# A change to a kernel

A Trainium2 kernel in raw Bass. Each change is traced through the code before it is run; then its result is given, and at the end why.

## The inputs

The reference program's inputs, by name, type and shape:

~~~text
x: float32 [32, 64, 512]
ctx_4096: float32 [32, 64, 512]
L0_xattn_wq: float32 [512, 4096]
L0_xattn_wk: float32 [512, 1024]
L0_xattn_wv: float32 [512, 1024]
L0_xattn_wo: float32 [4096, 512]
L0_ffn_W0: bfloat16 [1792, 512]
L0_ffn_bias0: bfloat16 [1792]
L0_ffn_W1: bfloat16 [512, 1792]
L0_ffn_bias1: bfloat16 [512]
L1_xattn_Wq: float32 [512, 512]
L1_xattn_Wk: float32 [512, 128]
L1_xattn_Wv: float32 [512, 128]
L1_xattn_Wo: float32 [512, 512]
L1_ffn_weight: float32 [512, 512]
L1_ffn_bias: float32 [512]
L1_ffn_centroids: float32 [64, 512]
L1_ffn_assignments: int32 [512]
~~~

## The kernel

This version passes the check below. Parts that the changes do not touch are left out, as marked.

~~~python
import math
import concourse.bass as bass
from concourse import mybir
from contextlib import ExitStack
F32 = mybir.dt.float32
F16 = mybir.dt.float16
BF16 = mybir.dt.bfloat16
U32 = mybir.dt.uint32
I32 = mybir.dt.int32
ALU = mybir.AluOpType
ACT = mybir.ActivationFunctionType
AX = mybir.AxisListType
P = 128
BATCH, SEQ, DIM = 32, 64, 512
TOKENS = BATCH * SEQ
TILES = TOKENS // P
KC = DIM // P
BLOCK = 512
BLOCKS = TOKENS // BLOCK
BT = BLOCK // P
BB = BLOCK // SEQ
GROUPS, REP = 8, 4
HEAD0 = 128
# ... lines 24 to 31 left out
WEIGHT_SCALE = 64.0
UNSCALE = 1.0 / WEIGHT_SCALE
PASSES = ((0, 0), (0, 1), (1, 0))
SCALE_STEPS = 15
SUBNORMAL = 1.5 * 2.0 ** -6
TO_GRID = 2.0 ** 20
# ... lines 38 to 44 stand in the diff
    stt = lambda o, a, c, b, op0, op1: dve.scalar_tensor_tensor(out=o, in0=a, scalar=c, in1=b, op0=op0, op1=op1)
    ops = (
        lambda: ts(clamped, amax, AMAX_MIN, None, ALU.max),
        lambda: ts(first, clamped, 1.0 / FP8_MAX, None, ALU.mult),
        lambda: ts(u(top), u(first), 0xFFFFF000, None, ALU.bitwise_and),
        lambda: tt(rest, first, top, ALU.subtract),
        lambda: stt(rem, top, -FP8_MAX, clamped, ALU.mult, ALU.add),
        lambda: stt(rem, rest, -FP8_MAX, rem, ALU.mult, ALU.add),
        lambda: stt(scale, rem, 1.0 / FP8_MAX, first, ALU.mult, ALU.add),
        lambda: tt(top, scale, first, ALU.subtract),
        lambda: dve.reciprocal(rest, scale),
        lambda: stt(rem, top, -FP8_MAX, rem, ALU.mult, ALU.add),
        lambda: tt(rem, rem, rest, ALU.mult),
        lambda: ts(top, rem, ABOVE, WIDE, ALU.is_gt, ALU.mult),
        lambda: stt(top, rem, BELOW, top, ALU.is_lt, ALU.subtract),
        lambda: ts(top, top, -NUDGE, 1.0 + NUDGE / 2, ALU.mult, ALU.add),
# ... lines 61 to 81 stand in the diff
    with stack:
        def sb(where, name, shape, dt):
            return where.enter_context(nc.sbuf_tensor(name, shape, dt))
        def pb(where, name, shape=(P, 512)):
            return where.enter_context(nc.psum_tensor(name, list(shape), F32))
        def sem(where, name):
            return where.enter_context(nc.semaphore(name))
        X = sb(stack, "X", [P, TILES, DIM], F32)
        ident = sb(stack, "ident", [P, P], F32)
        CT = sb(stack, "CT", [P, 2, KC, TOKENS], F16)
# ... lines 92 to 105 left out
        def ln_moments(dve, use, part):
            per, s, at = ln_part(use, part)
            for i in range(per):
                dve.bn_stats(bn[:, i, :], X[:, part * per + i, :]).then_inc(stat, 1)
# ... lines 110 to 116 left out
            dve.tensor_scalar(var_eps[:, s], mv[:, 0:per, 1], EPS, None, ALU.add).then_inc(var_ready, 1)
# ... lines 118 to 150 left out
        def norm_x(dve, part):
            dve.wait_ge(stats_ready, parts_before(1) + part + 1)
            for i in range(part * BT, (part + 1) * BT):
                dve.tensor_scalar(XB[:, i, :, :].rearrange("p c t -> p (c t)"), X[:, i, :], rstd[:, i:i + 1], nmr[:, i:i + 1],
                                  ALU.mult, ALU.add).then_inc(xb_done, 1)
# ... lines 156 to 166 left out
        VX, MX, QX = VW[:, 0, 0:KC, :], VW[:, 0, KC:2 * KC, :], VW[:, 1, 0:KC, :]
        x_sems = {n: sem(stack, "f0_" + n) for n in "xw_done xcut xbits xm_done xsum xq_done xqs_done".split()}
        def first_x_scalar(act):
            act.wait_ge(xstep, SCALE_STEPS)
# ... lines 171 to 173 left out
        def first_x_vector(dve):
            to_grid(dve, VX, MX, [x_sems[n] for n in ("xw_done", "xcut", "xbits", "xm_done", "xsum")], 1)
# ... lines 176 to 191 left out
        SQ, at = piece(bits16(W0T), 0, (KC, NQH), F32)
        SKV, at = piece(bits16(W0T), at, (KC, 2, HEAD0), F32)
        SO, at = piece(bits16(W0T), at, (REP, DIM), F32)
        WS1, at = piece(bits16(W0T), at, (2, 2, DIM), F16)
        WQ = sb(xt_scope, "WQ", [P, 2, KC, NQH], F16)
        WKV = sb(xt_scope, "WKV", [P, 2, KC, 2, HEAD0], F16)
# ... lines 198 to 220 left out
        SQ1, at = piece(bits16(W0T), 0, (KC, DIM), F32)
        SKV1, at = piece(bits16(W0T), at, (KC, 2, P), F32)
        SO1, at = piece(bits16(W0T), at, (REP, DIM), F32)
        ld1 = {n: sem(stack, "n1_" + n) for n in "sq_ld skv_ld so_ld".split()}
        SW, at = piece(bits16(W0T), 0, (4, DIM), F32)
        SC, at = piece(bits16(W0T), at, (DIM,), F32)
        BI, at = piece(bits16(W0T), at, (DIM,), F32)
        AS, at = piece(bits16(W0T), at, (DIM,), I32)
# ... lines 229 to 245 left out
        with ExitStack() as ph:
# ... lines 247 to 253 left out
            tp_done = sem(ph, "p0_tp_done")
# ... lines 255 to 259 left out
            def _(sp):
                for i in range(BLOCKS):
                    rows = slice(i * BLOCK, (i + 1) * BLOCK)
                    sp.dma_start(CS[:, i * BT:(i + 1) * BT, :],
                                 ctx[rows, :].rearrange("(t p) d -> p t d", p=P)).then_inc(c_ld[i], 16)
                    sp.dma_start(X[:, i * BT:(i + 1) * BT, :],
                                 x[rows, :].rearrange("(t p) d -> p t d", p=P)).then_inc(x_ld[i], 16)
# ... lines 267 to 270 left out
            def _(pool):
                pool.memset(ident[:, :], 0.0).then_inc(ident_ready, 1)
                pool.wait_ge(ident_ready, 1)
                pool.affine_select(out=ident[:, :], in_=ident[:, :], compare_op=ALU.not_equal, fill=1.0,
                                   base=0, pattern=[[-1, P]], channel_multiplier=1).then_inc(ident_ready, 1)
                for i in range(TILES):
                    pool.wait_ge(stats_ready, i // BT + 1)
                    if i >= 2:
                        pool.wait_ge(tp_done, UNITS.index((1, i - 2)) + 1)
                    pool.tensor_scalar(XN[:, i % 2, :], X[:, i, :], rstd[:, i:i + 1], nmr[:, i:i + 1],
                                       ALU.mult, ALU.add).then_inc(xn_ready, 1)
            @block.tensor
            def _(pe):
                pe.wait_ge(ident_ready, 2)
                for n, (x_too, i) in enumerate(UNITS):
# ... lines 286 to 296 left out
                    last.then_inc(tp_done, 1)
# ... lines 298 to 303 left out
            def _(act):
                for n in range(2 * TILES):
                    if n % (2 * BT) == 0:
                        ln_stats_scalar(act, 0, (n // (2 * BT),))
                    act.wait_ge(tp_done, n + 1)
                    act.activation(dst(n, 0), bank(n), ACT.Copy).then_inc(hi_done, 1)
# ... lines 310 to 312 left out
            def _(dve):
                for n in range(2 * TILES):
# ... lines 315 to 317 left out
                    dve.tensor_tensor(dst(n, 1), bank(n), dst(n, 0), ALU.subtract).then_inc(lo_done, 1)
                low_q(dve, 0)
                low_kv(dve, 0)
        attention0(nc, sb, pb, sem, X, ident, XT, CT, w0, w1, w0t, w1t, ahead_of_ffn0,
                   weights0, weight_sems0, (load_qkv, load_o), (high_q, high_kv, low_q, low_kv), piece, bits16, VW, first_x)
        xt_scope.close()
        ffn0(nc, sb, pb, sem, X, ident, ahead_of_ffn0, (xs, xr, xstep), (VX, MX, QX), x_sems, w1t, b0, b1,
             load_weights1, ln[:2])
        ffn0_scope.close()
        attention1(nc, sb, pb, sem, X, ident, CT, rstd, nmr, ln, (SQ1, SKV1, SO1), ld1, load_weights2)
        ffn1(nc, sb, pb, sem, X, ident, rstd, nmr, (ln_moments, ln_scales) + ln[1:], (SW, SC, BI, AS), ld2, out)
def attention0(nc, sb, pb, sem, X, ident, XT, CT, w0, w1, w0t_dram, w1t_dram, ahead_of_ffn0,
               weights, weight_sems, loads, splits, piece, bits16, VW, first_x):
    exp_scale = float(HEAD0) ** -0.5
    with ExitStack() as ph:
        W0T, XB, w0_ld, x_pieces, stats_x = ahead_of_ffn0
        SQ, SKV, SO, WQ, WKV, WS1 = weights
        load_qkv, load_o = loads
        high_q, high_kv, low_q, low_kv = splits
# ... lines 337 to 343 stand in the diff
        OT = sb(ph, "OT", [P, 2, REP, BLOCK], F16)
        words = bits16(XB)
        WB, at = piece(words, 0, (16, P), BF16)
        MW, at = piece(words, at, (8, P), F32)
        WS0, at = piece(words, at, (2, KC, 2 * P), F16)
        wa, ws, wr = (sb(ph, "w" + n, [P, 16], F32) for n in ("amax", "scale", "rec"))
        wtmp = sb(ph, "wtmp", [P, 5, 16], F32)
        sc = [pb(ph, f"sc{i}") for i in range(2)]
# ... lines 352 to 360 stand in the diff
        PREP = ((1, 0, 8), (2, 8, 16))
        def prepared(t, last):
            return [] if last else [(n, lo, hi) for n, (at, lo, hi) in enumerate(PREP) if at == t]
        def n_of(g, t, per, c):
            return g * (SPG * per) + (t * per + c)
        @block.sync
        def _(sp):
            with sp.Fori(0, GROUPS - 1) as g:
# ... lines 369 to 375 stand in the diff
                sp.dma_start(w0t_dram.rearrange("p (s c n) -> p s c n", s=2, c=KC)[:, :, :, bass.ds(g * 256, 256)],
                             WS0[:, :, :, :]).then_inc(S["w_st"], 16)
                sp.dma_start(w1t_dram.rearrange("p (s c n) -> p s c n", s=2, c=IC)[:, :, bass.ds(g * 2, 2), :],
                             WS1[:, :, :, :]).then_inc(S["w_st"], 16)
                sp.wait_ge(S["w_st"], g * 32 + 32)
                sp.wait_ge(S["o_lo"], g + 1)
                load_o(sp, g + 1)
            sp.wait_ge(S["qkv_lo"], 2 * GROUPS)
            sp.wait_ge(S["o_lo"], GROUPS)
# ... lines 385 to 391 stand in the diff
                    pool.wait_ge(S["wsum"], g * 2 + (n + 1))
                    pool.tensor_tensor(v, v, MW[:, 0:hi - lo, :], ALU.subtract).then_inc(S["wq_done"], 1)
                    pool.wait_ge(S["wq_done"], g * 2 + (n + 1))
                    pool.tensor_tensor(v, v, ws[:, lo:hi].unsqueeze(2).to_broadcast([P, hi - lo, P]), ALU.mult).then_inc(S["wqs_done"], 1)
            first_x[2](pool)
        @block.tensor
        def _(pe):
            def project(g, t, units):
                for u in units:
                    bank = pj[u % 2]
                    if u == 0:
                        pe.wait_ge(S["qkv_lo"], g * 2 + 2)
                    if not (isinstance(g, int) and g == 0 and t == 0 and u < 2):
                        pe.wait_ge(S["pj_lo"], n_of(g, t, 6, u - 1))
                    tokens = slice(t * BLOCK, (t + 1) * BLOCK)
                    if u < 5:
                        for n, (k, (a, b)) in enumerate([(k, ab) for ab in PASSES for k in range(KC)]):
                            w = WQ[:, a, k, u * HEAD0:(u + 1) * HEAD0] if u < 4 else WKV[:, a, k, 0, :]
                            src = XT if u < 4 else CT
                            last = pe.matmul(bank[:, :], w, src[:, b, k, tokens], start=n == 0, stop=n == 3 * KC - 1)
                    else:
                        for i in range(BT):
                            for n, (k, (a, b)) in enumerate([(k, ab) for ab in PASSES for k in range(KC)]):
                                own = slice(t * BLOCK + i * P, t * BLOCK + (i + 1) * P)
                                last = pe.matmul(bank[:, i * P:(i + 1) * P], CT[:, a, k, own], WKV[:, b, k, 1, :],
                                                 start=n == 0, stop=n == 3 * KC - 1)
                    last.then_inc(S["pj_done"], 1)
            def scores(g, t):
                pe.wait_ge(S["pj_lo"], n_of(g, t, 6, 5))
                for jp in range(2):
                    for b in range(BB):
                        for n, (qa, ka) in enumerate(PASSES):
                            last = pe.matmul(sc[jp][:, b * SEQ:(b + 1) * SEQ], QT[:, qa, b, 2 * jp:2 * jp + 2, :],
                                             KT[:, ka, b, :], start=n == 0, stop=n == 2)
                    last.then_inc(S["sc_done"], 1)
            def transpose_probs(g, t):
                pe.wait_ge(S["p_done"], n_of(g, t, 2, 2))
                for i in range(BT):
                    for jp in range(2):
                        at = (i % 2) * 256 + jp * P
                        last = pe.transpose(tv[i // 2][:, at:at + P],
# ... lines 433 to 454 stand in the diff
                        last = pe.matmul(xp[i % 2][:, :], OT[:, a, j, i * P:(i + 1) * P], WO[:, b, j, :],
                                         start=n == 0, stop=n == 3 * REP - 1)
                    last.then_inc(S["xp_done"], 1)
            def transpose_weights(g, n, lo, hi):
                pe.wait_ge(S["wqs_done"], g * 2 + (n + 1))
                for u in range(lo // 4, hi // 4):
                    pe.wait_ge(S["x_acc"], n_of(g, PREP[n][0], 4, 3 + u - lo // 4))
                    for i in range(4):
                        slot = i if u < 2 else (i % 2) * 2 + i // 2
                        last = pe.transpose(xp[u - lo // 4][:, slot * P:(slot + 1) * P], VW[:, n, 4 * u + i - lo, :], ident[:, :])
                    last.then_inc(S["wt_done"], 1)
            def group(g, last):
                for t in range(SPG):
                    nxt = (g, t + 1) if t < SPG - 1 else (g + 1, 0)
                    more = not (last and t == SPG - 1)
                    scores(g, t)
                    if more:
                        project(*nxt, range(4))
                    transpose_probs(g, t)
                    split = prepared(t - 1, last)
                    for p in split:
# ... lines 476 to 501 stand in the diff
            return WS0[:, part, :, u * P:(u + 1) * P] if u < 2 else WS1[:, part, :, (u - 2) * 256:(u - 1) * 256]
        @block.scalar
        def _(act):
            def weights_times_rec(g, n, lo, hi):
                act.wait_ge(S["wstep"], g * SCALE_STEPS + SCALE_STEPS)
                for c in range(lo, hi):
                    last = act.activation(VW[:, n, c - lo, :], WB[:, c, :], ACT.Copy, scale=wr[:, c:c + 1])
                last.then_inc(S["ww_done"], 1)
            def high_weights(g, n, lo, hi):
                for u in range(lo // 4, hi // 4):
                    act.wait_ge(S["wt_done"], g * 4 + (u + 1))
                    act.activation(w_out(0, u), w_bank(u, lo), ACT.Copy, scale=WEIGHT_SCALE).then_inc(S["wt_hi"], 1)
            def high(g, t, units):
                for u in units:
                    act.wait_ge(S["pj_done"], n_of(g, t, 6, u + 1))
                    if u < 4:
                        act.activation(QT[:, 0, :, u, :], q_bank(u), ACT.Copy, scale=UNSCALE).then_inc(S["pj_hi"], 1)
# ... lines 519 to 526 stand in the diff
                    more = not (last and t == SPG - 1)
# ... lines 528 to 537 stand in the diff
                        stats_x(act, t - 1)
                    for i in range(2):
                        act.wait_ge(S["tp_done"], n_of(g, t, 2, i + 1))
                        act.activation(PT[:, 0, 2 * i:2 * i + 2, :], tv[i][:, :].rearrange("p (i n) -> p i n", i=2),
                                       ACT.Copy).then_inc(S["tp_hi"], 1)
                    for p in prepared(t - 1, last):
# ... lines 544 to 567 stand in the diff
        @block.vector
        def _(dve):
            def low(g, t, u):
                dve.wait_ge(S["pj_hi"], n_of(g, t, 6, u + 1))
                if u < 5:
                    to = (QT[:, 1, :, u, :], QT[:, 0, :, u, :]) if u < 4 else (KT[:, 1, :, :], KT[:, 0, :, :])
# ... lines 574 to 592 stand in the diff
                    dve.scalar_tensor_tensor(out=w_out(1, u), in0=w_bank(u, lo), scalar=WEIGHT_SCALE, in1=w_out(0, u),
                                             op0=ALU.mult, op1=ALU.subtract).then_inc(S["wt_lo"], 1)
            def scores_less_max(g, t, jp):
                s3 = sc[jp][:, :].rearrange("p (b k) -> p b k", b=BB)
                dve.wait_ge(S["sc_done"], n_of(g, t, 2, jp + 1))
                dve.reduce_max(ST[:, 0, jp, :], s3, AX.X).then_inc(S["max_done"], 1)
                dve.wait_ge(S["max_done"], n_of(g, t, 2, jp + 1))
                dve.tensor_tensor(E[:, jp, :, :], s3, ST[:, 0, jp, :].unsqueeze(2).to_broadcast([P, BB, SEQ]),
                                  ALU.subtract).then_inc(S["sub_done"], 1)
            def normalise(g, t, jp):
                at = n_of(g, t, 2, jp + 1)
                dve.wait_ge(S["exp_done"], at)
                dve.reduce_sum(ST[:, 1, jp, :], E[:, jp, :, :], AX.X).then_inc(S["sum_done"], 1)
                dve.wait_ge(S["sum_done"], at)
                dve.reciprocal(ST[:, 2, jp, :], ST[:, 1, jp, :]).then_inc(S["rcp_done"], 1)
                dve.wait_ge(S["rcp_done"], at)
                dve.tensor_tensor(E[:, jp, :, :], E[:, jp, :, :], ST[:, 2, jp, :].unsqueeze(2).to_broadcast([P, BB, SEQ]),
                                  ALU.mult).then_inc(S["p_done"], 1)
            def group(g, last):
                for t in range(SPG):
                    nxt = (g, t + 1) if t < SPG - 1 else (g + 1, 0)
                    more = not (last and t == SPG - 1)
# ... lines 615 to 618 left out
                    scores_less_max(g, t, 1)
                    if more:
                        low(*nxt, 0)
                    normalise(g, t, 0)
                    if more:
                        low(*nxt, 1)
# ... lines 625 to 630 stand in the diff
                    x_ahead(1)
                    for i in range(2):
                        dve.wait_ge(S["tp_hi"], n_of(g, t, 2, i + 1))
                        dve.tensor_tensor(PT[:, 1, 2 * i:2 * i + 2, :], tv[i][:, :].rearrange("p (i n) -> p i n", i=2),
                                          PT[:, 0, 2 * i:2 * i + 2, :], ALU.subtract).then_inc(S["tp_lo"], 1)
                    for p in prepared(t - 1, last):
                        low_weights(g, *p)
# ... lines 638 to 660 stand in the diff
                                                 op0=ALU.mult, op1=ALU.add).then_inc(S["x_acc"], 1)
                        if i == 0:
# ... lines 663 to 668 stand in the diff
                low(0, 0, u)
            with dve.Fori(0, GROUPS - 1) as g:
                group(g, False)
            group(GROUPS - 1, True)
def ffn0(nc, sb, pb, sem, X, ident, ahead_of_ffn0, x_scales, x_buffers, x_sems, w1t_dram, b0, b1,
         load_weights1, ln_stats):
    with ExitStack() as ph:
# ... lines 676 to 678 left out
        W1T = sb(ph, "W1T", [P, 2, IC, DIM], F16)
# ... lines 680 to 682 left out
        VX, MX, QX = x_buffers
        XD = sb(ph, "XD", [P, 2, 2, KC, P], F16)
        DB = sb(ph, "DB", [P, 2, IC, P], BF16)
        da = sb(ph, "damax", [P, IC], F32)
        ds_, dr = (sb(ph, "d" + n, [P, 2, IC], F32) for n in ("scale", "rec"))
# ... lines 688 to 699 left out
        S = {n: sem(ph, "f0_" + n) for n in names.split()} | x_sems
# ... lines 701 to 709 left out
        def live(tile):
            return fixed(tile) is None or 0 <= fixed(tile) < TILES
# ... lines 712 to 731 left out
        def _(pe):
# ... lines 733 to 766 left out
            def step(i):
                old, nxt = ahead(i, -2), ahead(i, 1)
# ... lines 769 to 793 left out
        def _(act):
            def x_times_rec(i):
                if live(ahead(i, -1)):
                    act.wait_ge(S["xqs_done"], count(i, 1, 0))
                if fixed(i) in range(0, TILES, BT):
                    act.wait_ge(xstep, (fixed(i) // BT + 1) * SCALE_STEPS)
# ... lines 800 to 802 left out
            def d_times_rec(i):
                r = i[1] % 2
                act.wait_ge(S["dstep"], count(i, SCALE_STEPS, SCALE_STEPS))
# ... lines 806 to 810 left out
            def d_times_scale(i, ns):
                r = i[1] % 2
                for n in ns:
                    act.wait_ge(S["dq_done"], count(i, 2, n // 2 + 1))
                    for c in range(*GROUP_OF[n]):
                        if c == HALVES[1][0]:
                            act.wait_ge(S["dq_done"], count(i, 2, 2))
                        last = act.activation(VD[:, r, c, :], VD[:, r, c, :], ACT.Copy, scale=ds_[:, r, c:c + 1])
                    last.then_inc(S["dqs_done"], 1)
            def gelu(i, qs):
                for q in qs:
                    act.wait_ge(S["d_done"], count(i, 4, q + 1))
                    act.activation(DB[:, i[1] % 2, :, :].rearrange("p c t -> p (c t)")[:, q * NQ:(q + 1) * NQ],
                                   db[q][:, 0:NQ], ACT.Gelu, scale=UNSCALE).then_inc(S["gelu_done"], 1)
            def out_e(i):
                act.wait_ge(S["e_done"], count(i, 1, 1))
                if live(ahead(i, -2)):
                    act.wait_ge(S["x_done"], count(i, 1, -1))
                act.activation(EB[:, i[1] % 2, :], eb[:, :], ACT.Copy, scale=UNSCALE).then_inc(S["eb_done"], 1)
            def high_x(i):
                act.wait_ge(S["xt_done"], count(i, 1, 1))
                act.activation(XD[:, i[1] % 2, 0, :, :], xt[:, :].rearrange("p (k t) -> p k t", k=KC), ACT.Copy).then_inc(S["xt_hi"], 1)
            def high_e(i, ns):
                for n in ns:
                    a, b = GROUP_OF[n]
                    act.wait_ge(S["et_done"], count(i, 4, n + 1))
                    act.activation(DT[:, 0, a:b, :], et_bank(n), ACT.Copy).then_inc(S["et_hi"], 1)
            def step(i):
                older, old, hidden, nxt, after = (ahead(i, by) for by in (-3, -2, -1, 1, 2))
                if live(older):
                    out_e(older)
# ... lines 842 to 852 stand in the diff
                    high_x(nxt)
                if live(after):
                    x_times_rec(after)
# ... lines 856 to 862 stand in the diff
                    stats_x(act, 2)
                if fixed(i) == X3_STEPS[1]:
                    stats_x(act, 3)
                if fixed(i) in LN_STEPS:
                    stats_scalar(act, 2, LN_STEPS[fixed(i)])
            steps(act, step)
        @block.vector
        def _(dve):
            def quant_x(i):
                to_grid(dve, VX[:, :, :], MX[:, :, :],
                        [S[n] for n in ("xw_done", "xcut", "xbits", "xm_done", "xsum")], count(i, 1, 1))
            def amax_d(i, n):
# ... lines 875 to 877 left out
                dve.tensor_reduce(da[:, a:b], DB[:, r, a:b, :], AX.X, ALU.max, apply_absolute_value=True).then_inc(S["da_done"], 1)
# ... lines 879 to 885 left out
            def off_grid_d(i):
                r = i[1] % 2
                dve.wait_ge(S["dsum"], count(i, 1, 1))
                for a, b in HALVES:
                    dve.tensor_tensor(VD[:, r, a:b, :], VD[:, r, a:b, :], MD[:, a:b, :], ALU.subtract).then_inc(S["dq_done"], 1)
            def low_x(i):
                dve.wait_ge(S["xt_hi"], count(i, 1, 1))
                dve.tensor_tensor(XD[:, i[1] % 2, 1, :, :], xt[:, :].rearrange("p (k t) -> p k t", k=KC), XD[:, i[1] % 2, 0, :, :],
                                  ALU.subtract).then_inc(S["xt_lo"], 1)
            def low_e(i, ns):
                for n in ns:
                    a, b = GROUP_OF[n]
                    dve.wait_ge(S["et_hi"], count(i, 4, n + 1))
                    dve.tensor_tensor(DT[:, 1, a:b, :], et_bank(n), DT[:, 0, a:b, :], ALU.subtract).then_inc(S["et_lo"], 1)
            def step(i):
                old, hidden, nxt, after = (ahead(i, by) for by in (-2, -1, 1, 2))
                if live(old):
                    low_e(old, (0, 1))
                if live(hidden):
                    grid_d(hidden)
                    off_grid_d(hidden)
                if live(i):
                    amax_d(i, 0)
                if live(old):
# ... lines 910 to 920 stand in the diff
                    if fixed(i) == X3_STEPS[n]:
                        piece(dve, 3)
                for part in LN_STEPS.get(fixed(i), ()):
                    dve.wait_ge(S["x_done"], (part + 1) * BT)
                    stats_vector(dve, 2, (part,))
            dve.wait_ge(S["b_ld"], 32)
            dve.wait_ge(S["bias_zeroed"], 2)
            for scaled, bias in ((B0S, B0), (B1S, B1)):
                dve.tensor_scalar(scaled[0:1, :], bias[:, :], WEIGHT_SCALE, None, ALU.mult).then_inc(S["bias_ready"], 1)
            steps(dve, step)
        @block.gpsimd
        def _(pool):
            def quant_x(i):
                V, M = VX[:, :, :], MX[:, :, :]
                pool.wait_ge(S["xsum"], count(i, 1, 1))
                pool.tensor_tensor(V, V, M, ALU.subtract).then_inc(S["xq_done"], 1)
                if live(ahead(i, -1)):
                    pool.wait_ge(S["xt_lo"], count(i, 1, 0))
                pool.wait_ge(S["xq_done"], count(i, 1, 1))
                pool.tensor_tensor(QX[:, :, :], V, xs[:, nr(i), :].unsqueeze(2).to_broadcast([P, KC, P]),
                                   ALU.mult).then_inc(S["xqs_done"], 1)
            def add_x(i):
                pool.wait_ge(S["eb_done"], count(i, 1, 1))
                pool.tensor_tensor(X[:, nr(i), :], X[:, nr(i), :], EB[:, i[1] % 2, :], ALU.add).then_inc(S["x_done"], 1)
            def step(i):
                older, nxt = (ahead(i, by) for by in (-3, 1))
# ... lines 947 to 956 left out
def attention1(nc, sb, pb, sem, X, ident, CT, rstd, nmr, ln, staged, loaded, load_weights2):
    exp_scale = float(HEAD1) ** -0.5
    HALF = TILES // 2
    with ExitStack() as ph:
        QT = sb(ph, "QT1", [P, 2, BATCH, REP, SEQ], F16)
        KT = sb(ph, "KT1", [P, 2, TOKENS], F16)
        V = sb(ph, "V1", [P, 2, TILES, P], F16)
        WO = sb(ph, "WO1", [P, 2, REP, DIM], F16)
# ... lines 965 to 972 left out
        with ExitStack() as part:
            WQ = sb(part, "WQ1", [P, 2, KC, REP, GROUPS, HEAD1], F16)
            WKV = sb(part, "WKV1", [P, 2, KC, 2, P], F16)
            XT = sb(part, "XT1", [P, 2, KC, TOKENS], F16)
            SQ, SKV, SO = staged
            XN = sb(part, "XN1", [P, 2, DIM], F32)
            tp = [pb(part, f"n1_tp{i}") for i in range(2)]
            pj = [pb(part, f"n1_pj{i}") for i in range(2)]
# ... lines 981 to 985 left out
            def _(pool):
                pool.memset(mask[:, :], 1.0).then_inc(S["mask_done"], 1)
                for n, (step, base, cm) in enumerate(((-HEAD1, 0, 1), (HEAD1, HEAD1 - 1, -1))):
                    pool.wait_ge(S["mask_done"], n + 1)
                    pool.affine_select(out=mask[:, :], in_=mask[:, :], compare_op=ALU.is_ge, fill=0.0, base=base,
                                       pattern=[[step, GROUPS]], channel_multiplier=cm).then_inc(S["mask_done"], 1)
                for t in range(TILES):
                    pool.wait_ge(stats_ready, parts_before(2) + t // BT + 1)
                    if t >= 2:
                        pool.wait_ge(S["tp_done"], t - 1)
                    pool.tensor_scalar(XN[:, t % 2, :], X[:, t, :], rstd[:, t:t + 1], nmr[:, t:t + 1],
                                       ALU.mult, ALU.add).then_inc(S["xn_done"], 1)
                pool.wait_ge(S["mask_done"], 3)
                pool.wait_ge(S["pj_lo"], 5)
# ... lines 1000 to 1002 left out
            def _(pe):
                def transposes(blk):
                    for i in range(BT):
                        pe.wait_ge(S["xn_done"], blk * BT + (i + 1))
                        if not (isinstance(blk, int) and blk == 0 and i < 2):
                            pe.wait_ge(S["tp_lo"], blk * BT + (i - 1))
                        for k in range(KC):
                            last = pe.transpose(tp[i % 2][:, k * P:(k + 1) * P], XN[:, i % 2, k * P:(k + 1) * P], ident[:, :])
                        last.then_inc(S["tp_done"], 1)
# ... lines 1012 to 1056 left out
            def _(act):
# ... lines 1058 to 1061 left out
                def high(blk, units):
                    for u in units:
                        act.wait_ge(S["pj_done"], blk * 6 + (u + 1))
                        to, bank = pj_views(0, blk, u)
                        act.activation(to, bank, ACT.Copy, scale=UNSCALE).then_inc(S["pj_hi"], 1)
# ... lines 1067 to 1082 left out
            def _(dve):
                def low_x(blk, i):
                    dve.wait_ge(S["tp_hi"], blk * BT + (i + 1))
                    dve.tensor_tensor(x_out(1, blk, i), tp_bank(i), x_out(0, blk, i), ALU.subtract).then_inc(S["tp_lo"], 1)
                def low(blk, units):
                    for u in units:
                        dve.wait_ge(S["pj_hi"], blk * 6 + (u + 1))
                        to, bank = pj_views(1, blk, u)
                        dve.scalar_tensor_tensor(out=to, in0=bank, scalar=UNSCALE, in1=pj_views(0, blk, u)[0],
                                                 op0=ALU.mult, op1=ALU.subtract).then_inc(S["pj_lo"], 1)
# ... lines 1093 to 1113 left out
        with ExitStack() as part:
# ... lines 1115 to 1117 left out
            PT = sb(part, "PT1", [P, 2, 4, 2, 256], F16)
            OT = sb(part, "OT1", [P, 2, 2, REP, P], F16)
# ... lines 1120 to 1128 left out
            def n_of(p, r, per, c):
                return p * (2 * per) + (r * per + c)
# ... lines 1131 to 1164 left out
            def _(pe):
                def scores(p, r, t, us):
                    for u in us:
                        b, jp = u // 2, u % 2
# ... lines 1169 to 1187 left out
                def weigh_values(p, r, b):
                    if b == 0:
                        pe.wait_ge(S["vm_done"], n_of(p, r, 1, 1))
                        if not first(p, r):
                            pe.wait_ge(S["ot_lo"], n_of(p, r, 1, 0))
                    n = 0
                    for h in range(2):
                        pe.wait_ge(S["tp_lo"], n_of(p, r, 4, 2 * b + h + 1))
                        for q in range(2):
                            gp = 2 * h + q
                            for va, pa in PASSES:
                                last = pe.matmul(ob[:, b * 256:(b + 1) * 256], VM[:, r, va, b, gp * P:(gp + 1) * P],
                                                 PT[:, pa, 2 * b + h, q, :], start=n == 0, stop=n == 11)
                                n += 1
                    if b == 1:
                        last.then_inc(S["ot_done"], 1)
# ... lines 1204 to 1233 left out
            def o_bank():
                return ob[:, :].rearrange("p (b j t) -> p b j t", b=2, j=REP)
            def o_out(r, part_):
                return OT[:, r, part_, :, :].rearrange("p j (b t) -> p b j t", b=2)
            @block.scalar
            def _(act):
# ... lines 1240 to 1251 left out
                def high(p, r, u):
                    act.wait_ge(S["tp_done"], n_of(p, r, 4, u + 1))
                    act.activation(PT[:, 0, u, :, :], t_bank(u), ACT.Copy).then_inc(S["tp_hi"], 1)
# ... lines 1255 to 1289 left out
            def _(dve):
# ... lines 1291 to 1309 left out
                def low(p, r, u):
                    dve.wait_ge(S["tp_hi"], n_of(p, r, 4, u + 1))
                    dve.tensor_tensor(PT[:, 1, u, :, :], t_bank(u), PT[:, 0, u, :, :], ALU.subtract).then_inc(S["tp_lo"], 1)
                def low_o(p, r):
                    dve.wait_ge(S["ot_hi"], n_of(p, r, 1, 1))
                    dve.tensor_tensor(o_out(r, 1), o_bank(), o_out(r, 0), ALU.subtract).then_inc(S["ot_lo"], 1)
# ... lines 1316 to 1337 left out
def ffn1(nc, sb, pb, sem, X, ident, rstd, nmr, ln, staged, loaded, out):
# ... lines 1339 to 1341 left out
    with ExitStack() as ph:
# ... lines 1343 to 1353 left out
        cs = sb(ph, "cs", [P, 2, 4], F32)
# ... lines 1355 to 1366 left out
        S = {n: sem(ph, "f1_" + n) for n in names.split()} | loaded
# ... lines 1368 to 1380 left out
        def live(p):
            return not isinstance(p, int) or p < HALF
# ... lines 1383 to 1459 left out
        def _(act):
# ... lines 1461 to 1466 left out
            def high(p, r):
                act.wait_ge(S["tp_done"], p * 2 + (FIRST + r + 1))
                act.activation(XT[:, r, 0, :, :], x_bank(r), ACT.Copy).then_inc(S["tp_hi"], 1)
# ... lines 1470 to 1476 left out
            def step(p):
# ... lines 1478 to 1490 left out
        def _(dve):
# ... lines 1492 to 1505 left out
            def low(p, r):
                dve.wait_ge(S["tp_hi"], p * 2 + (FIRST + r + 1))
                dve.tensor_tensor(XT[:, r, 1, :, :], x_bank(r), XT[:, r, 0, :, :], ALU.subtract).then_inc(S["tp_lo"], 1)
# ... lines 1509 to 1527 left out
            def step(p):
# ... lines 1529 to 1591 left out
~~~

## The check

Each version is built for the chip and then run in the instruction-level simulator with its race detector on. The run must end, and the outputs must be finite and agree with the reference within bounds. A version can fail by a data race, a semaphore race, a deadlock, NaN or inf, wrong values, a read of memory that it has not written, or a refusal by the build. The simulator fills memory that was never written with NaN and refuses most reads of bytes that still belong to an earlier tile.

## Change 1, to the kernel above

~~~diff
--- before.py
+++ after.py
@@ -38,7 +38,7 @@
 HALF_ULP = FP8_MAX * 2.0 ** -24
 BELOW, ABOVE = -HALF_ULP / 1.75, HALF_ULP / 1.3125
 NUDGE, WIDE = 2.0 ** -18, 12.0
-def quant_scales(dve, amax, scale, rec, tmp, step, base):
+def quant_scales(dve, amax, scale, rec, tmp, step, base, part=(0, SCALE_STEPS)):
     u = lambda a: a.bitcast(U32)
     clamped, first, top, rest, rem = (tmp[:, i] for i in range(5))
     ts, tt = dve.tensor_scalar, dve.tensor_tensor
@@ -61,21 +61,23 @@
         lambda: tt(rec, rest, top, ALU.mult),
     )
     assert len(ops) == SCALE_STEPS
-    for n, op in enumerate(ops):
+    for n in range(*part):
         if n:
             dve.wait_ge(step, base + n)
-        op().then_inc(step, 1)
-def to_grid(dve, V, M, sems, at):
+        ops[n]().then_inc(step, 1)
+def to_grid(dve, V, M, sems, at, part=(0, 4)):
     w_done, cut, bits, m_done, done = sems
-    dve.wait_ge(w_done, at)
-    dve.tensor_scalar(V.bitcast(U32), V.bitcast(U32), 0xFFFFFF00, None, ALU.bitwise_and).then_inc(cut, 1)
-    dve.wait_ge(cut, at)
-    dve.tensor_scalar(M.bitcast(U32), V.bitcast(U32), 0x7F800000, 0x00400000,
-                      ALU.bitwise_and, ALU.bitwise_or).then_inc(bits, 1)
-    dve.wait_ge(bits, at)
-    dve.tensor_scalar(M, M, SUBNORMAL, TO_GRID, ALU.max, ALU.mult).then_inc(m_done, 1)
-    dve.wait_ge(m_done, at)
-    dve.tensor_tensor(V, V, M, ALU.add).then_inc(done, 1)
+    for n in range(*part):
+        dve.wait_ge(sems[n], at)
+        if n == 0:
+            dve.tensor_scalar(V.bitcast(U32), V.bitcast(U32), 0xFFFFFF00, None, ALU.bitwise_and).then_inc(cut, 1)
+        elif n == 1:
+            dve.tensor_scalar(M.bitcast(U32), V.bitcast(U32), 0x7F800000, 0x00400000,
+                              ALU.bitwise_and, ALU.bitwise_or).then_inc(bits, 1)
+        elif n == 2:
+            dve.tensor_scalar(M, M, SUBNORMAL, TO_GRID, ALU.max, ALU.mult).then_inc(m_done, 1)
+        else:
+            dve.tensor_tensor(V, V, M, ALU.add).then_inc(done, 1)
 def fused_decoder_kernel(nc, x, ctx, wq0, wk0, wv0, wo0, w0, b0, w1, b1,
                          wq1, wk1, wv1, wo1, weight, bias, centroids, assignments, out):
     stack = ExitStack()
@@ -337,7 +339,7 @@
         WO = sb(ph, "WO", [P, 2, REP, DIM], F16)
         QT = sb(ph, "QT", [P, 2, BB, REP, SEQ], F16)
         KT = sb(ph, "KT", [P, 2, BB, SEQ], F16)
-        V = sb(ph, "V", [P, 2, BT, 2, HEAD0], F16)
+        V = sb(ph, "V", [P, 2, 2, BT, HEAD0], F16)
         E = sb(ph, "E", [P, 2, BB, SEQ], F32)
         ST = sb(ph, "ST", [P, 3, 2, BB], F32)
         PT = sb(ph, "PT", [P, 2, BT, REP * SEQ], F16)
@@ -352,9 +354,9 @@
         pj = [pb(ph, f"pj{i}") for i in range(2)]
         tv = [pb(ph, f"tv{i}") for i in range(2)]
         xp = [pb(ph, f"xp{i}") for i in range(2)]
-        names = ("zeroed o_hi o_lo sc_done pj_done tp_done pv_done xp_done "
+        names = ("o_hi o_lo sc_done pj_done tp_done pv_done xp_done "
                  "exp_done pj_hi tp_hi ot_hi max_done sub_done sum_done rcp_done p_done pj_lo tp_lo ot_lo x_acc "
-                 "wb_ld wa_done wstep ww_done wcut wbits wm_done wsum wqs_done wq_done wt_done wt_hi wt_lo w_st")
+                 "wb_ld wb2_ld wa_done wstep ww_done wcut wbits wm_done wsum wqs_done wq_done wt_done wt_hi wt_lo w_st")
         S = {n: sem(ph, "a0_" + n) for n in names.split()} | weight_sems
         block = ph.enter_context(nc.Block())
         SPG = BLOCKS
@@ -369,7 +371,7 @@
                 sp.dma_start(WB[:, 0:8, :].rearrange("p (t c) k -> p t (c k)", t=2),
                              w0[bass.ds(g * 256, 256), :].rearrange("(t p) k -> p t k", p=P)).then_inc(S["wb_ld"], 16)
                 sp.dma_start(WB[:, 8:16, :].rearrange("p (t c) k -> p t (c k)", t=4),
-                             w1[:, bass.ds(g * 256, 256)].rearrange("(t p) k -> p t k", p=P)).then_inc(S["wb_ld"], 16)
+                             w1[:, bass.ds(g * 256, 256)].rearrange("(t p) k -> p t k", p=P)).then_inc(S["wb2_ld"], 16)
                 sp.wait_ge(S["qkv_lo"], g * 2 + 2)
                 load_qkv(sp, g + 1)
                 sp.wait_ge(S["wt_lo"], g * 4 + 4)
@@ -385,7 +387,6 @@
             sp.dma_start(W0T[:, :, :, :], w0t_dram.rearrange("p (s c n) -> p s c n", s=2, c=KC)).then_inc(w0_ld, 16)
         @block.gpsimd
         def _(pool):
-            pool.memset(V[:, :, :, :, :], 0.0).then_inc(S["zeroed"], 1)
             with pool.Fori(0, GROUPS - 1) as g:
                 for n, (t, lo, hi) in enumerate(PREP):
                     v = VW[:, n, 0:hi - lo, :]
@@ -433,22 +434,23 @@
                                             E[:, jp, 2 * i:2 * i + 2, :], ident[:, :])
                     if i % 2:
                         last.then_inc(S["tp_done"], 1)
-            def weigh_values(g, t):
-                pe.wait_ge(S["pj_lo"], n_of(g, t, 6, 6))
-                for i in range(BT):
-                    if i < 2:
-                        pe.wait_ge(S["tp_lo"], n_of(g, t, 2, 2))
-                    else:
-                        pe.wait_ge(S["ot_lo"], n_of(g, t, 4, i - 1))
-                    for h in range(2):
-                        for n, (a, b) in enumerate(PASSES):
-                            last = pe.matmul(tv[i % 2][:, h * 256:(h + 1) * 256], V[:, a, i, h, :], PT[:, b, i, :],
-                                             start=n == 0, stop=n == 2)
-                    last.then_inc(S["pv_done"], 1)
+            def weigh_values(g, t, pair):
+                if pair == 0:
+                    pe.wait_ge(S["pj_lo"], n_of(g, t, 6, 6))
+                    pe.wait_ge(S["tp_lo"], n_of(g, t, 2, 2))
+                else:
+                    pe.wait_ge(S["ot_lo"], n_of(g, t, 4, 2))
+                for s in range(2):
+                    for n, (a, b) in enumerate(PASSES):
+                        for h in range(2):
+                            rows = slice(h * SEQ, (h + 1) * SEQ)
+                            last = pe.matmul(tv[h][:, s * 256:(s + 1) * 256], V[rows, t % 2, a, 2 * pair + s, :],
+                                             PT[rows, b, 2 * pair + s, :], start=n == 0, stop=n == 2)
+                last.then_inc(S["pv_done"], 1)
             def project_out(g, t):
                 pe.wait_ge(S["o_lo"], g + 1)
                 for i in range(BT):
-                    pe.wait_ge(S["ot_lo"], n_of(g, t, 4, i + 1))
+                    pe.wait_ge(S["ot_lo"], n_of(g, t, 4, 2 * (i // 2) + 2))
                     if i >= 2:
                         pe.wait_ge(S["x_acc"], n_of(g, t, 4, i - 1))
                     for n, (j, (a, b)) in enumerate([(j, ab) for j in range(REP) for ab in PASSES]):
@@ -476,26 +478,26 @@
                         transpose_weights(g, *p)
                     if more:
                         project(*nxt, (4,))
-                    weigh_values(g, t)
+                    weigh_values(g, t, 0)
                     if more:
                         project(*nxt, (5,))
+                    weigh_values(g, t, 1)
                     for n, lo, hi in split:
                         pe.wait_ge(S["wt_lo"], g * 4 + hi // 4)
                     project_out(g, t)
             pe.sem_inc(S["xp_done"], 1)
-            pe.wait_ge(S["zeroed"], 1)
             project(0, 0, range(6))
             with pe.Fori(0, GROUPS - 1) as g:
                 group(g, False)
             group(GROUPS - 1, True)
         def q_bank(u):
             return pj[u % 2][:, :].rearrange("p (b t) -> p b t", b=BB)
-        def v_bank(h):
-            return pj[1][h * 64:(h + 1) * 64, :].rearrange("p (i d) -> p i d", i=BT)
-        def o_bank(i):
-            return tv[i % 2][:, :].rearrange("p (b j t) -> p b j t", b=2, j=REP)
-        def o_out(part, i):
-            return OT[:, part, :, i * P:(i + 1) * P].rearrange("p j (b t) -> p b j t", b=2)
+        def v_bank():
+            return pj[1][:, :].rearrange("p (i d) -> p i d", i=BT)
+        def o_bank(h):
+            return tv[h][:, :].rearrange("p (s j t) -> p s j t", s=2, j=REP)
+        def o_out(part, pair, h):
+            return OT[:, part, :, pair * 256:(pair + 1) * 256].rearrange("p j (s b t) -> p b s j t", s=2, b=2)[:, h, :, :, :]
         def w_bank(u, lo):
             return xp[u - lo // 4][:, :].rearrange("p (c n) -> p c n", c=4 if u < 2 else 2)
         def w_out(part, u):
@@ -519,8 +521,11 @@
                     elif u == 4:
                         act.activation(KT[:, 0, :, :], q_bank(u), ACT.Copy, scale=UNSCALE).then_inc(S["pj_hi"], 1)
                     else:
-                        act.activation(V[0:64, 0, :, 0, :], v_bank(0), ACT.Copy, scale=UNSCALE)
-                        act.activation(V[64:128, 0, :, 1, :], v_bank(1), ACT.Copy, scale=UNSCALE).then_inc(S["pj_hi"], 1)
+                        act.activation(V[:, t % 2, 0, :, :], v_bank(), ACT.Copy, scale=UNSCALE).then_inc(S["pj_hi"], 1)
+            def high_out(g, t, pair):
+                act.wait_ge(S["pv_done"], n_of(g, t, 2, pair + 1))
+                for h in range(2):
+                    act.activation(o_out(0, pair, h), o_bank(h), ACT.Copy).then_inc(S["ot_hi"], 1)
             def group(g, last):
                 for t in range(SPG):
                     nxt = (g, t + 1) if t < SPG - 1 else (g + 1, 0)
@@ -528,10 +533,14 @@
                     for jp in range(2):
                         act.wait_ge(S["sub_done"], n_of(g, t, 2, jp + 1))
                         act.activation(E[:, jp, :, :], E[:, jp, :, :], ACT.Exp, scale=exp_scale).then_inc(S["exp_done"], 1)
-                    if more:
-                        high(*nxt, range(2))
+                        if more:
+                            high(*nxt, (jp,))
                     for p in prepared(t, last):
                         weights_times_rec(g, *p)
+                    if t == 0:
+                        act.wait_ge(S["so_ld"], g * 16 + 16)
+                        act.wait_ge(S["xp_done"], g * (SPG * 4) + 1)
+                        act.activation(WO[:, 0, :, :], SO[:, :, :], ACT.Copy, scale=WEIGHT_SCALE).then_inc(S["o_hi"], 1)
                     if more:
                         high(*nxt, range(2, 4))
                     if last and t in (1, 2):
@@ -544,24 +553,17 @@
                         high_weights(g, *p)
                     if t == SPG - 2 and not last:
                         high_q(act, g + 1)
-                    if t == 0:
-                        act.wait_ge(S["so_ld"], g * 16 + 16)
-                        act.wait_ge(S["xp_done"], g * (SPG * 4) + 1)
-                        act.activation(WO[:, 0, :, :], SO[:, :, :], ACT.Copy, scale=WEIGHT_SCALE).then_inc(S["o_hi"], 1)
                     if more:
                         high(*nxt, (4,))
-                    for i in range(BT):
-                        act.wait_ge(S["pv_done"], n_of(g, t, 4, i + 1))
-                        act.activation(o_out(0, i), o_bank(i), ACT.Copy).then_inc(S["ot_hi"], 1)
+                    high_out(g, t, 0)
                     if more:
                         high(*nxt, (5,))
+                    high_out(g, t, 1)
                     if t == SPG - 2 and not last:
                         high_kv(act, g + 1)
                     if last and t == SPG - 1:
                         first_x[0](act)
-            high(0, 0, range(5))
-            act.wait_ge(S["zeroed"], 1)
-            high(0, 0, (5,))
+            high(0, 0, range(6))
             with act.Fori(0, GROUPS - 1) as g:
                 group(g, False)
             group(GROUPS - 1, True)
@@ -574,19 +576,23 @@
                     dve.scalar_tensor_tensor(out=to[0], in0=q_bank(u), scalar=UNSCALE, in1=to[1],
                                              op0=ALU.mult, op1=ALU.subtract).then_inc(S["pj_lo"], 1)
                 else:
-                    for h in range(2):
-                        rows = slice(h * 64, (h + 1) * 64)
-                        last = dve.scalar_tensor_tensor(out=V[rows, 1, :, h, :], in0=v_bank(h), scalar=UNSCALE,
-                                                        in1=V[rows, 0, :, h, :], op0=ALU.mult, op1=ALU.subtract)
-                    last.then_inc(S["pj_lo"], 1)
-            def scale_weights(g):
-                dve.wait_ge(S["wb_ld"], g * 32 + 32)
-                dve.tensor_reduce(wa[:, :], WB[:, :, :], AX.X, ALU.max, apply_absolute_value=True).then_inc(S["wa_done"], 1)
-                dve.wait_ge(S["wa_done"], g + 1)
-                quant_scales(dve, wa[:, :], ws[:, :], wr[:, :], wtmp, S["wstep"], g * SCALE_STEPS)
-            def weights_to_grid(g, n, lo, hi):
+                    dve.scalar_tensor_tensor(out=V[:, t % 2, 1, :, :], in0=v_bank(), scalar=UNSCALE, in1=V[:, t % 2, 0, :, :],
+                                             op0=ALU.mult, op1=ALU.subtract).then_inc(S["pj_lo"], 1)
+            def low_out(g, t, pair):
+                for h in range(2):
+                    dve.wait_ge(S["ot_hi"], n_of(g, t, 4, 2 * pair + h + 1))
+                    dve.tensor_tensor(o_out(1, pair, h), o_bank(h), o_out(0, pair, h), ALU.subtract).then_inc(S["ot_lo"], 1)
+            def amax_weights(g, half):
+                cs = slice(half * 8, (half + 1) * 8)
+                dve.wait_ge(S["wb2_ld" if half else "wb_ld"], g * 16 + 16)
+                dve.tensor_reduce(wa[:, cs], WB[:, cs, :], AX.X, ALU.max, apply_absolute_value=True).then_inc(S["wa_done"], 1)
+            def scale_weights(g, part):
+                if part[0] == 0:
+                    dve.wait_ge(S["wa_done"], g * 2 + 2)
+                quant_scales(dve, wa[:, :], ws[:, :], wr[:, :], wtmp, S["wstep"], g * SCALE_STEPS, part)
+            def weights_to_grid(g, n, lo, hi, part):
                 to_grid(dve, VW[:, n, 0:hi - lo, :], MW[:, 0:hi - lo, :],
-                        [S[x] for x in ("ww_done", "wcut", "wbits", "wm_done", "wsum")], g * 2 + (n + 1))
+                        [S[x] for x in ("ww_done", "wcut", "wbits", "wm_done", "wsum")], g * 2 + (n + 1), (part, part + 1))
             def low_weights(g, n, lo, hi):
                 for u in range(lo // 4, hi // 4):
                     dve.wait_ge(S["wt_hi"], g * 4 + (u + 1))
@@ -625,6 +631,10 @@
                     normalise(g, t, 1)
                     if more:
                         low(*nxt, 2)
+                    if t == 0:
+                        dve.wait_ge(S["o_hi"], g + 1)
+                        dve.scalar_tensor_tensor(out=WO[:, 1, :, :], in0=SO[:, :, :], scalar=WEIGHT_SCALE, in1=WO[:, 0, :, :],
+                                                 op0=ALU.mult, op1=ALU.subtract).then_inc(S["o_lo"], 1)
                     x_ahead(0)
                     if more:
                         low(*nxt, 3)
@@ -638,23 +648,14 @@
                     if more:
                         low(*nxt, 4)
                     x_ahead(2)
-                    for i in range(BT):
-                        dve.wait_ge(S["ot_hi"], n_of(g, t, 4, i + 1))
-                        dve.tensor_tensor(o_out(1, i), o_bank(i), o_out(0, i), ALU.subtract).then_inc(S["ot_lo"], 1)
-                    if t == 0:
-                        dve.wait_ge(S["o_hi"], g + 1)
-                        dve.scalar_tensor_tensor(out=WO[:, 1, :, :], in0=SO[:, :, :], scalar=WEIGHT_SCALE, in1=WO[:, 0, :, :],
-                                                 op0=ALU.mult, op1=ALU.subtract).then_inc(S["o_lo"], 1)
+                    low_out(g, t, 0)
+                    if more:
+                        low(*nxt, 5)
+                    low_out(g, t, 1)
                     if t == SPG - 2 and not last:
                         low_q(dve, g + 1)
                     x_ahead(3)
-                    if more:
-                        low(*nxt, 5)
-                    for p in prepared(t, last):
-                        weights_to_grid(g, *p)
                     for i in range(BT):
-                        if t == 0 and i == 2 and not last:
-                            scale_weights(g)
                         dve.wait_ge(S["xp_done"], n_of(g, t, 4, i + 2))
                         xt = X[:, t * BT + i, :]
                         dve.scalar_tensor_tensor(out=xt, in0=xp[i % 2][:, :], scalar=UNSCALE, in1=xt,
@@ -663,6 +664,12 @@
                             x_ahead(4)
                             if last and t == SPG - 1:
                                 first_x[1](dve)
+                        if t == 0 and not last:
+                            if i < 2:
+                                amax_weights(g, i)
+                            scale_weights(g, ((0, 0), (0, 3), (3, 11), (11, SCALE_STEPS))[i])
+                        for p in prepared(t, last):
+                            weights_to_grid(g, *p, i)
                         if i == 1 and t == SPG - 2 and not last:
                             low_kv(dve, g + 1)
             for u in range(6):
@@ -842,11 +849,7 @@
                 if live(old):
                     high_e(old, (0, 1))
                 if live(i):
-                    gelu(i, (0, 1))
-                if live(hidden):
-                    d_times_scale(hidden, (0, 1))
-                if live(i):
-                    gelu(i, (2,))
+                    gelu(i, (0, 1, 2))
                 if live(old):
                     high_e(old, (2, 3))
                 if live(nxt):
@@ -856,7 +859,7 @@
                 if live(i):
                     gelu(i, (3,))
                 if live(hidden):
-                    d_times_scale(hidden, (2, 3))
+                    d_times_scale(hidden, range(4))
                 if live(i):
                     d_times_rec(i)
                 if fixed(i) == X2_STEPS[1]:
@@ -910,11 +913,11 @@
                     low_e(old, (2, 3))
                 if live(nxt):
                     low_x(nxt)
-                if live(after):
-                    quant_x(after)
                 if live(i):
                     amax_d(i, 1)
                     scales_d(i)
+                if live(after):
+                    quant_x(after)
                 for n, piece in enumerate(x_pieces):
                     if fixed(i) == X2_STEPS[n]:
                         piece(dve, 2)
~~~

### Trace

1. Hunks in the diff's order.
- `quant_scales` and `to_grid` gain a `part` range and issue only steps `range(*part)`.
- `V` becomes `[P, 2, 2, BT, HEAD0]`: slot `t % 2`, then hi/lo, then chunk.
- Semaphore `zeroed` goes and `wb2_ld` appears; the second `WB` load counts on it.
- Pool's `memset` of `V` goes.
- `weigh_values` takes a `pair` and uses 64-row operands into `tv[h]`. `project_out` waits on `ot_lo` by pair.
- PE `group` puts `project(*nxt, (5,))` between the pairs. The views `v_bank`, `o_bank` and `o_out` change.
- ACT: V is written in one op, `high_out` is new, `high(*nxt, (jp,))` moves into the exp loop, and the WO split moves earlier.
- DVE: `low_out`, `amax_weights` by halves, `scale_weights` and `weights_to_grid` by parts, WO low moved earlier, and the tail loop carries the parts.
- `ffn0`: `d_times_scale` runs once over `range(4)`, and `quant_x` follows `scales_d`.

2. Shared helpers. With default parts, `quant_scales` runs 0..14 and `to_grid` runs 0..3. The unpacking `w_done, cut, bits, m_done, done = sems` makes `sems[n]` the wait of step n (0 ww_done, 1 wcut, 2 wbits, 3 wm_done). The old sequence is reproduced for unsplit callers.

3. `V` without zeroes. Could a read meet unwritten bytes? The matmul reads `V[rows, t % 2, a, 2 * pair + s, :]`. ACT writes all 128 partitions of `V[:, t % 2, 0, :, :]`, DVE all of part 1. PE waits `pj_lo` at `n_of(g, t, 6, 6)`, which is 6 at g=0, t=0. Every byte is written first, so zero padding is no longer needed.

4. Reuse of a V slot. Tile t+2 writes slot `t % 2` after `pj_done` of its unit 5, which PE issues during group t+1, behind `weigh_values(g, t, 1)`. The Trainium skill's TensorE page states that matmuls start and complete in program order, so that increment also covers the old read. From t=3 the next tile is (g+1, 0), slot 0, while slot 1 is being read.

5. PSUM of `weigh_values`. Rows 0:64 and 64:128 are two row tiles. The skill's PSUM page forbids different row tiles in one bank at once; h=0 goes to `tv[0]`, h=1 to `tv[1]`, separate banks. Within `tv[h]`, the s=1 group starts after s=0's three passes finished, so its `start` clears no open group. Output is [128, 256], half a bank.

6. Counts for the output path. `pv_done` rises 2 per tile, and `high_out` waits `n_of(g, t, 2, pair + 1)`: 1 and 2 at t=0, 7 and 8 at t=3. `ot_hi` and `ot_lo` rise 4 per tile; pair 1 on PE waits `n_of(g, t, 4, 2)`, when both banks have been read. `project_out` i=0,1 waits 2 and i=2,3 waits 4. The next tile's transposes into `tv` come after that last wait on PE. `o_out` splits 256 columns as s·128 + b·64 + t, matching the bank's `s j t`.

7. Order of the early part of a tile at g=0, t=0. ACT: exp 0, high 0, exp 1, high 1, WO, high 2 and 3. WO waits `so_ld` 16 and `xp_done` 1, the latter supplied by `pe.sem_inc(S["xp_done"], 1)`. The group-0 SO load is not printed. For g=1 the wait is 17, after all 16 `project_out` units. DVE's low 0 needs only high 0; PE's project 2 and 3 need low 0 and low 1. No cycle shows here.

8. Weight loads. `amax_weights(g, 0)` waits `wb_ld` at g·16+16, and half 1 waits `wb2_ld` at g·16+16. One DMA per trip raises each, and SP issues the next trip's only after its wait on `wt_lo` at g·4+4, which DVE raises behind these waits, so no partial count of another transfer can satisfy it.

9. The tail loop on DVE at g=0, t=0. The printed order is
`if i < 2: amax_weights(g, i)` and then `scale_weights(g, ((0, 0), (0, 3), (3, 11), (11, SCALE_STEPS))[i])`.
Does the empty part at i=0 really do nothing? `scale_weights` begins `if part[0] == 0: dve.wait_ge(S["wa_done"], g * 2 + 2)`. For i=0 the part is (0, 0), so `part[0] == 0` holds and the wait on 2 is issued, although `range(0, 0)` issues no step.

10. Who raises `wa_done`? Only `amax_weights`, once per half. At i=0 half 0 has run and the count is 1. Half 1 is issued at i=1 on the same vector queue, behind the wait. The vector queue is strict FIFO, so the wait holds the instruction that would satisfy it. The condition `t == 0 and not last` is true inside the `Fori` body, since `group(g, False)` is called there. In general the count at that point is g·2+1 against g·2+2; the first trip already stops.

11. What stops with it. DVE has issued `x_acc` 1 of tile 0. PE's `project_out` i=3 waits `x_acc` at `n_of(0, 0, 4, 2)` = 2, never reached. ACT in tile 1 waits `sub_done`, which DVE would raise. Pool waits `wsum`. Nothing times out of this.

12. Remaining places. `weights_to_grid(g, *p, i)` waits for `ww_done` at i=0, and ACT issues its producer early in the same tile, behind `wstep` from tile 0; that fits once `wstep` is complete. In `ffn0`, `d_times_scale(hidden, range(4))` needs `dq_done` 1 and 2, both issued by DVE's `off_grid_d(hidden)` before its work on tile i. `quant_x(after)` after `scales_d(i)` delays `xsum`; several neighbouring lines are left out, and the run does not get that far.

13. Weighing. The V, PSUM and counting changes close on printed waits. The self-wait of steps 9 and 10 is independent of timing and is met in the first group's first tile, before anything in `ffn0`. The forecast is a deadlock on the vector engine at `wa_done` >= 2.

Verdict before the run: it deadlocks (chance of passing: 3 in 100).

### Result

The version deadlocked.

~~~text
DeadlockException: Deadlock detected!
simulate(): machine quiescent with 32 timeline(s) still parked — deadlock:
  core 0 I-1057: parked on SemWait { wait: SyncWait { sync_type: semaphore, id: 160, ant_name: Some("a0_x_acc"), wait_mode: sem_ge_reg, wait_value: None, wait_reg: Some("PE_tmp_993") }, receive_overhead_ns: 29 }
  core 0 I-2922: parked on SemWait { wait: SyncWait { sync_type: semaphore, id: 153, ant_name: Some("a0_sub_done"), wait_mode: sem_ge_reg, wait_value: None, wait_reg: Some("Activation_tmp_2919") }, receive_overhead_ns: 8 }
  core 0 I-3315: parked on SemWait { wait: SyncWait { sync_type: semaphore, id: 163, ant_name: Some("a0_wa_done"), wait_mode: sem_ge_reg, wait_value: None, wait_reg: Some("DVE_tmp_3312") }, receive_overhead_ns: 11 }
  core 0 I-612: parked on SemWait { wait: Sy
~~~

## Trying a fix

Steps 9 and 10 found this fault. I-3315 is parked on `a0_wa_done` through `DVE_tmp_3312`; I-1057 on `a0_x_acc` and I-2922 on `a0_sub_done` are its followers, and the fourth entry is cut. The wait must be issued only with the part that runs scale step 0.

~~~diff
--- before.py
+++ after.py
@@ -588,5 +588,5 @@
                 dve.tensor_reduce(wa[:, cs], WB[:, cs, :], AX.X, ALU.max, apply_absolute_value=True).then_inc(S["wa_done"], 1)
             def scale_weights(g, part):
-                if part[0] == 0:
+                if 0 in range(*part):
                     dve.wait_ge(S["wa_done"], g * 2 + 2)
                 quant_scales(dve, wa[:, :], ws[:, :], wr[:, :], wtmp, S["wstep"], g * SCALE_STEPS, part)
~~~

At i=0 the range (0, 0) holds no step, so no wait is issued. At i=1 half 1 is issued first, and the wait at g·2+2 then guards step 0, which reads all of `wa`. No count or space changes. The remaining risk is a second fault past the old stop: the grid steps spread over the tail loop, or the later `d_times_scale` and `quant_x` in `ffn0`, whose tensor-engine order is left out. The printed waits show neither. Chance of passing: 88 in 100.

The patched version passed the check.

The run confirms the cause: the wait now comes at i=1, behind both reductions, and the version ends with agreeing outputs; the patched version was not run on a chip. The patch cures the fault and gives up nothing, since the parts stay spread over the tail loop and the same 15 steps run. The printed lines show no second place to mend. The other hunks passed only together, so none is proven alone.

## Why change 1 failed

The rule is in the code: a wait must not stand on a queue ahead of the only increment that can satisfy it.

Before the change `scale_weights` was one piece, called once at i=2. It issued its single reduction first and then waited for `g + 1`, so the increment always stood ahead of the wait.

A chip would hang too (not run): no other printed line raises `wa_done`, and the Trainium skill's TensorE page calls the Vector queue strict FIFO.

The trace in hindsight. The forecast of a deadlock was right, and steps 9 and 10 decided it. Step 11 also named the stalls on `x_acc` and on `sub_done`; both semaphores are in the message, which does not print the value waited for. Pool on `wsum` is not in the part shown. Step 3 gave only half the reason why the zeroes can go. The old matmul contracted over all 128 rows, and the zeroes kept the other batch's 64 rows out of the sum. The new one takes only the 64 rows of its own batch, through `V[rows, ...]` and `PT[rows, ...]`; that every byte is written first is not enough by itself.

The patched version settles in the simulator the doubts about V without zeroes, the two row tiles into `tv[0]` and `tv[1]`, the earlier WO split and the `ffn0` reordering, since the repair leaves them alone. Steps 7 and 12 had left open the group-0 SO load and part of `ffn0`, which are not printed; the run met no fault there.

To carry over. When work is cut into parts and interleaved in a loop, check what an empty part still emits: a wait guarded by the part's start can land on the queue before the increments it counts.
